# A change to a kernel

A Trainium2 kernel in raw Bass. Each change is traced through the code before it is run; then its result is given, and at the end why.

## The inputs

From the reference program:

~~~python
kernel_name = 'mk_flamingo_gated_d1_seqx_r8_0289f3'
~~~

The reference program's inputs, by name, type and shape:

~~~text
x: float32 [32, 64, 512]
ctx_4096: float32 [32, 64, 512]
fside_Bx32xSxS2_0: float32 [32, 32, 64, 64]
mask_BxSxS2_bk0: bool [32, 64, 64]
g_xattn: float32 [1]
g_ffn: float32 [1]
L0_xattn_Wq: float32 [512, 4096]
L0_xattn_Wk: float32 [512, 4096]
L0_xattn_Wv: float32 [512, 4096]
L0_xattn_Wo: float32 [4096, 512]
L0_ffn_weight: float32 [512, 512]
L0_ffn_bias: float32 [512]
L0_ffn_lora_A: float32 [3, 16, 512]
L0_ffn_lora_B: float32 [3, 512, 16]
L0_ffn_lora_start_indices: int32 [4]
~~~

## The kernel

This version passes the check below. Parts that the changes do not touch are left out, as marked.

~~~python
from contextlib import ExitStack
import numpy as np
import concourse.bass as bass
from concourse import mybir
F32 = mybir.dt.float32
F32R = mybir.dt.float32r
I32 = mybir.dt.int32
U8 = mybir.dt.uint8
ALU = mybir.AluOpType
ACT = mybir.ActivationFunctionType
X = mybir.AxisListType.X
P = 128
NB = 32
S = 64
D = 512
H = 32
DH = 128
NL = 3
R = 16
C = D // P
BLK = 512
BLOCKS = NB * S // BLK
PB = BLK // P
BATCHES = BLK // S
G = 4
GROUPS = BLOCKS * H // G
SLOTS = BLOCKS * H
LAST = SLOTS - 1
OT_BUFS = 5
BIAS_ROW = S
PAIR = 2 * P
SCALE = float(DH) ** -0.5
EPS = 1e-5
MASKED = -1e30
LEAD, FFN = 0, 1
FFN_SUMS, FFN_PIECES, FFN_TURNS, LORA, DENSE = (5, 6), (7, 8, 11, 12), (9, 10, 13, 14), (15, 16), (17, 18, 19, 20)
X_LOAD, LEAD_SUMS, LEAD_PIECES, LEAD_TURNS = 21, (22, 25), (23, 24, 27, 28), (25, 26, 29, 30)
LORA_PIECES = (5, 6)
def turn_at(n):
    b, s = divmod(n, H)
    if n < SLOTS and b > 0 and s in FFN_TURNS:
        return FFN, b - 1, FFN_TURNS.index(s)
    if n < SLOTS and b < BLOCKS - 1 and s in LEAD_TURNS:
        return LEAD, b + 1, LEAD_TURNS.index(s)
    return None
def sums_at(n):
    b, s = divmod(n, H)
    if n < SLOTS and b > 0 and s in FFN_SUMS:
        return FFN, b - 1, FFN_SUMS.index(s)
    if n < SLOTS and b < BLOCKS - 1 and s in LEAD_SUMS:
        return LEAD, b + 1, LEAD_SUMS.index(s)
    return None
def lora_at(n):
    b, s = divmod(n, H)
    return (b - 1, LORA.index(s)) if n < SLOTS and b > 0 and s in LORA else None
def dense_at(n):
    b, s = divmod(n, H)
    return (b - 1, DENSE.index(s)) if n < SLOTS and b > 0 and s in DENSE else None
def piece_at(n):
    b, s = divmod(n, H)
    if n < SLOTS and b == 0 and s in LORA_PIECES:
        return 2 + LORA_PIECES.index(s), "lora", LORA_PIECES.index(s)
    if n < SLOTS and b > 0 and s in FFN_PIECES:
        return 8 * b + FFN_PIECES.index(s), "dense", FFN_PIECES.index(s)
    if n < SLOTS and b < BLOCKS - 1 and s in LEAD_PIECES:
        return 8 * b + 4 + LEAD_PIECES.index(s), "context", LEAD_PIECES.index(s)
    return None
PIECES = 28
def run(norm, b):
    if norm == LEAD:
        return max(2 * b - 1, 0)
    return 2 * b + 2 if b < BLOCKS - 1 else 2 * BLOCKS - 1
def values_at(n):
    if n % G == G - 1 and n < LAST:
        return n // G + 1, (0, 1)
    if n % G == 0 and 0 < n < SLOTS:
        return n // G, (2, 3)
    return None
def output_at(n):
    if n % G in (1, 2) and n > G and n < SLOTS:
        return n // G - 1, (0, 1) if n % G == 1 else (2, 3)
    return None
# ... lines 83 to 95 left out
FIRST_JOBS = [("v", 0, t) for t in range(PB)] + [("turn", LEAD, 0, t) for t in range(PB)]
LAST_JOBS = ([("o", GROUPS - 1, t) for t in range(PB)] + [("turn", FFN, BLOCKS - 1, t) for t in range(PB)]
             + [("lora", BLOCKS - 1, p) for p in range(2)] + [("dense", BLOCKS - 1, t) for t in range(PB)])
ALL_JOBS = FIRST_JOBS + [j for n in range(SLOTS) for j in jobs_in(n)] + LAST_JOBS
NUMBER = {j: i for i, j in enumerate(ALL_JOBS)}
ROUNDED = {}
for _j in ALL_JOBS:
    if _j[0] in ("v", "turn"):
        ROUNDED[_j] = len(ROUNDED) + 1
def raw_count(n):
    return n if n <= LAST - 3 else n - 2
def flamingo_block(nc, x, ctxt, pair_bias, mask, wq, wk, wv, wo, g_xattn, g_ffn, wf, fbias, lora_a, lora_b,
                   lora_starts, lora_const, out):
    with ExitStack() as ctx:
        def sb(name, shape, dt=F32):
            return ctx.enter_context(nc.sbuf_tensor(name, shape, dt))
        def two(name, shape):
            return [sb(f"{name}_{p}", shape, F32R) for p in ("hi", "lo")]
        def pb(name):
            return ctx.enter_context(nc.psum_tensor(name, [P, 512], F32))
        def sem(name):
            return ctx.enter_context(nc.semaphore(name))
        xt = [two(f"xt{i}", [P, C, BLK]) for i in range(2)]
        ct = [two(f"ct{i}", [P, C, BLK]) for i in range(2)]
        acc = [sb(f"acc{i}", [P, PB, D]) for i in range(2)]
        raw_q, raw_k = sb("raw_q", [P, C, DH]), sb("raw_k", [P, C, DH])
        raw_vo = [sb(f"raw_vo{i}", [P, 512]) for i in range(2)]
        q_w, k_w = two("wq", [P, C, DH]), two("wk", [P, C, DH])
        v_w, o_w = two("wv", [P, C, G * DH]), two("wo", [P, G, D])
        qt = two("qt", [P, BLK])
        kt = sb("kt", [P, PB, 2, P], F32R)
        v = two("v", [P, 3, PB, G * DH // 2])
        ot = [two(f"ot{i}", [P, BLK]) for i in range(OT_BUFS)]
        pt = sb("pt", [P, PB, 2, P], F32R)
        raw_bias = [sb(f"raw_bias{i}", [P, 2, PB, S]) for i in range(2)]
        score = sb("score", [P, PB, S])
        attn = sb("attn", [P, BLK])
        prob = sb("prob", [P, PB, S])
# ... lines 134 to 140 left out
        row_kept = sb("row_kept", [P, BLOCKS * PB])
        a_w, b_w = two("a", [P, C, P]), two("b", [P, D])
        lora_u = sb("lora_u", [P, PAIR])
        stage = [sb(f"stage{i}", [P, 512]) for i in range(2)]
# ... lines 145 to 162 left out
        s_two = ctx.enter_context(nc.psum_tensor("s_two", [P, PB, 2, P], F32))
        pv_two = ctx.enter_context(nc.psum_tensor("pv_two", [P, PB, 2, P], F32))
        turned = pv_two[:, 0, :, :].rearrange("p a (c s) -> p (a c) s", s=S)
        raw_q_in, raw_k_in, mask_in, gate_in, g1_in, starts_in, const_in = (
            sem(f"{m}_in") for m in ("raw_q", "raw_k", "mask", "gate", "g1", "starts", "const"))
        raw_vo_in, stage_in, bias_in, lead_ct_in = (
            [sem(f"{m}_in{i}") for i in range(2)] for m in ("raw_vo", "stage", "bias", "lead_ct"))
        x_in, lead_wv_in, stored = ([sem(f"{m}{i}") for i in range(PB)] for m in ("x_in", "lead_wv_in", "stored"))
        q_ps, k_ps, s_ps, pv_ps, vo_ps = (sem(f"{m}_ps") for m in ("q", "k", "s", "pv", "vo"))
        q_hi, k_hi, vo_hi, pt_hi, ot_hi, wq_hi, wk_hi, wv_hi, wo_hi, stage_hi, lead_ct_hi, lora_hi = (
            sem(f"{m}_hi") for m in ("q", "k", "vo", "pt", "ot", "wq", "wk", "wv", "wo", "stage", "lead_ct", "lora"))
        q_lo, k_lo, pt_lo, ot_lo, wq_lo, wk_lo, wv_lo, wo_lo, stage_lo, lead_ct_lo, lora_lo = (
            sem(f"{m}_lo") for m in ("q", "k", "pt", "ot", "wq", "wk", "wv", "wo", "stage", "lead_ct", "lora"))
        vo_free, ot_b, ot_sum, acc_done = sem("vo_free"), sem("ot_b"), sem("ot_sum"), sem("acc_done")
        gate_done, exp_done, var_done, pow_done, bias_done = (
            sem(f"{m}_done") for m in ("gate", "exp", "var", "pow", "bias"))
        score_b_done, score_done, max_done, shift_done, sum_done, inv_done, rscale_done, prob_done = (
            sem(f"{m}_done") for m in ("score_b", "score", "max", "shift", "sum", "inv", "rscale", "prob"))
        stats_done, aggr_done, rstd_done, xn_done = (
            sem(f"{m}_done") for m in ("stats", "aggr", "rstd", "xn"))
        ident_done, zero_done, seg_done, mask_done, kept_done, half_done, row_done, pt_zero, square_done, turn_done = (
            sem(f"{m}_done") for m in ("ident", "zero", "seg", "mask", "kept", "half", "row", "pt_zero", "square", "turn"))
        def parts(pair, *at):
            return [p[at] for p in pair]
        def cols(i, n):
            return slice(i * n, (i + 1) * n)
        def by(bank, n):
            return bank[:, :].rearrange("p (a b) -> p a b", a=n)
        def flat(t):
            return t.rearrange("p a b -> p (a b)")
        def f32(part):
            return part.bitcast(F32)
        def v_at(part, g, t):
            return v[part][:, 0:g % 2 + 2:g % 2 + 1, t, :]
        def wait(eng, done, count):
            if count > 0:
                eng.wait_ge(done, count)
        def bank_of(job):
            return vo_bank[NUMBER[job] % 2]
        def k_part(part):
            return kt[:, :, part, :]
        def mm3(pe, to, left, right, first, last):
            pe.matmul(to, left[0], right[0], start=first, stop=False)
            pe.matmul(to, left[0], right[1], start=False, stop=False)
            return pe.matmul(to, left[1], right[0], start=False, stop=last)
        def both(pe, to, left, right):
            pe.matmul(to, left[0], right, start=True, stop=False)
            return pe.matmul(to[:, 0, :], left[1], right[:, 0], start=False, stop=True)
        block = ctx.enter_context(nc.Block())
        @block.sync
        def _(sp):
            def load(to, src, done):
                sp.dma_start(to, src).then_inc(done, 16)
            def head(m):
                wait(sp, wq_lo, m)
                load(flat(raw_q[:, :, :]), wq[m % H], raw_q_in)
                wait(sp, wk_lo, m)
                load(flat(raw_k[:, :, :]), wk[m % H], raw_k_in)
            def raw_pair(n):
                i, g = n % G, n // G
                for k in range(2):
                    if i in (1, 2) and g + 1 < GROUPS:
                        piece = 2 * (i - 1) + k
                        wait(sp, wo_lo, G * (g - 1) + 2 + k + 1 if i == 1 else 0)
                        wait(sp, wv_lo, G * (g + 1) + k + 1 if i == 2 else 0)
                        load(raw_vo[k][:, :], wv[C * ((g + 1) % (H // G)) + piece], raw_vo_in[k])
                    elif i == G - 1 and n < SLOTS:
                        wait(sp, wv_lo, min(G * (g + 1) + 2 + k + 1, G * GROUPS))
                        wait(sp, wo_lo, G * (g - 1) + 2 + k + 1)
                        load(raw_vo[k][:, :], wo[(G * g + k) % H], raw_vo_in[k])
                    elif i == 0 and n > 0:
                        sp.wait_ge(wo_lo, G * (g - 1) + k + 1)
                        load(raw_vo[k][:, :], wo[(G * (g - 1) + 2 + k) % H], raw_vo_in[k])
            def bias(m):
                wait(sp, score_b_done, 2 * m - 2)
                load(raw_bias[m % 2][:, :, :, :].rearrange("p a b c -> p (a b c)"), pair_bias[m], bias_in[m % 2])
            def piece(z):
                if z >= PIECES:
                    return
                b, s = divmod(z, 8)
                to, done = stage[z % 2], stage_in[z % 2]
                wait(sp, stage_lo, z - 1 if z >= 4 else 0)
                if z == 2:
                    sp.wait_ge(zero_done, 1)
                    sp.dma_start(by(to, C)[:, :, 0:NL * R], lora_a).then_inc(done, 16)
                elif z == 3:
                    sp.wait_ge(zero_done, 2)
                    sp.dma_start(to[0:NL * R, :], lora_b).then_inc(done, 16)
                    sp.dma_start(to[BIAS_ROW:BIAS_ROW + 1, :], fbias).then_inc(done, 16)
                elif s < 4:
                    load(to[:, :], wf[s], done)
                else:
                    load(to[:, :], ctxt[C * (b + 1) + s - 4], done)
            def store(b, t):
                sp.wait_ge(vo_free, NUMBER["dense", b, t] + 1)
                sp.dma_start(out[PB * b + t], acc[b % 2][:, t, :]).then_inc(stored[t], 16)
            for c in range(2):
                load(xn[c][:, :], ctxt[c], lead_ct_in[c])
                load(acc[0][:, c, :], x[c], x_in[c])
            for c in range(2):
                load(stage[c][:, :], ctxt[2 + c], stage_in[c])
                load(acc[0][:, 2 + c, :], x[2 + c], x_in[2 + c])
            sp.dma_start(mask_u8[:, :, :], mask).then_inc(mask_in, 16)
            bias(0)
            bias(1)
            head(1)
            raw_pair(1)
            piece(2)
            piece(3)
            for n in range(SLOTS):
                b, s = divmod(n, H)
                if n + 2 < SLOTS:
                    head(n + 2)
                if n % 2 == 0 and 2 <= n < SLOTS - 2:
                    bias(n // 2 + 1)
                if n > 0:
                    raw_pair(n + 1)
                at = piece_at(n)
                if at:
                    piece(at[0] + 2)
                if dense_at(n):
                    store(*dense_at(n))
                if s == X_LOAD and b < BLOCKS - 1:
                    if b == 0:
                        sp.wait_ge(wv_lo, C)
                    for t in range(PB):
                        wait(sp, stored[t], 16 * b)
                        load(acc[(b + 1) % 2][:, t, :], x[PB * (b + 1) + t], x_in[t])
            for t in range(PB):
                store(BLOCKS - 1, t)
            for t in range(PB):
                sp.wait_ge(stored[t], 16 * BLOCKS)
        @block.tensor
        def _(pe):
            def queries(n):
                b = n // H
                if n % H == 0:
                    pe.wait_ge(vo_free, NUMBER["turn", LEAD, b, PB - 1] + 1)
                pe.wait_ge(wq_lo, n + 1)
                wait(pe, q_lo, n)
                for c in range(C):
                    mm = mm3(pe, q_bank[:, :], parts(q_w, slice(None), c, slice(None)),
                             parts(xt[b % 2], slice(None), c, slice(None)), c == 0, c == C - 1)
                mm.then_inc(q_ps, 1)
            def keys(n):
                b = n // H
                pe.wait_ge(wk_lo, n + 1)
                wait(pe, k_lo, n)
                for c in range(C):
                    mm = mm3(pe, k_bank[:, :], parts(k_w, slice(None), c, slice(None)),
                             parts(ct[b % 2], slice(None), c, slice(None)), c == 0, c == C - 1)
                mm.then_inc(k_ps, 1)
            def context_ready(b):
                if b == 0:
                    pe.wait_ge(lead_ct_lo, 2)
                    pe.wait_ge(stage_lo, 2)
                else:
                    pe.wait_ge(stage_lo, 8 * b)
            def values(g, t):
                job, b = ("v", g, t), g // (H // G)
                if t == 0:
                    pe.wait_ge(wv_lo, C * (g + 1))
                    if g % (H // G) == 0:
                        context_ready(b)
                wait(pe, vo_free, NUMBER[job] - 1)
                for c in range(C):
                    mm = mm3(pe, bank_of(job)[:, :], parts(ct[b % 2], slice(None), c, cols(t, P)),
                             parts(v_w, slice(None), c, slice(None)), c == 0, c == C - 1)
                mm.then_inc(vo_ps, 1)
            def output(g, t):
                job = ("o", g, t)
                if t == 0:
                    pe.wait_ge(ot_lo, G * (g + 1))
                    pe.wait_ge(wo_lo, G * (g + 1))
                wait(pe, vo_free, NUMBER[job] - 1)
                for h in range(G):
                    mm = mm3(pe, bank_of(job)[:, :], parts(ot[(G * g + h) % OT_BUFS], slice(None), cols(t, P)),
                             parts(o_w, slice(None), h, slice(None)), h == 0, h == G - 1)
                mm.then_inc(vo_ps, 1)
            def main_job(n, k):
                if values_at(n):
                    g, tiles = values_at(n)
                    values(g, tiles[k])
                elif output_at(n):
                    g, tiles = output_at(n)
                    output(g, tiles[k])
            def scores(n):
                pe.wait_ge(q_lo, n + 1)
                pe.wait_ge(k_lo, n + 1)
                wait(pe, score_done, n)
                for m in range(PB):
                    mm = both(pe, s_two[:, m, :, :], parts(qt, slice(None), cols(m, P)), kt[:, m, :, :])
                mm.then_inc(s_ps, 1)
            def attention(n):
                g, h = divmod(n, G)
                pe.wait_ge(vo_free, NUMBER["v", g, PB - 1] + 1)
                pe.wait_ge(pt_lo, n + 1)
                wait(pe, ot_sum, n)
                for t in range(PB):
                    mm = both(pe, pv_two[:, t, :, :], parts(v, slice(None), h // 2 * (1 + g % 2), t, cols(h % 2, DH)), pt[:, t, :, :])
                mm.then_inc(pv_ps, 1)
            def turn(norm, b, t):
                job = ("turn", norm, b, t)
                pe.wait_ge(xn_done, PB * run(norm, b) + t + 1)
                wait(pe, vo_free, NUMBER[job] - 1)
                for c in range(C):
                    mm = pe.transpose(bank_of(job)[:, cols(c, P)], xn[t % 2][:, cols(c, P)], ident[:, :])
                mm.then_inc(vo_ps, 1)
            def lora_inner(b, p):
                job = ("lora", b, p)
                wait(pe, vo_free, max(NUMBER[job] - 1, NUMBER["turn", FFN, b, 2 * p + 1] + 1))
                if b == 0:
                    pe.wait_ge(stage_lo, 4)
                for c in range(C):
                    mm = mm3(pe, bank_of(job)[:, 0:PAIR], parts(a_w, slice(None), c, slice(None)),
                             parts(xt[b % 2], slice(None), c, cols(p, PAIR)), c == 0, c == C - 1)
                mm.then_inc(vo_ps, 1)
            def dense(b, t):
                job = ("dense", b, t)
                if t == 0:
                    pe.wait_ge(stage_lo, 8 * min(b + 1, BLOCKS - 1) + C)
                wait(pe, vo_free, NUMBER[job] - 1)
                f_w = ct[0 if b == BLOCKS - 1 else b % 2]
                for c in range(C):
                    mm3(pe, bank_of(job)[:, :], parts(xt[b % 2], slice(None), c, cols(t, P)),
                        parts(f_w, slice(None), c, slice(None)), c == 0, False)
                pe.wait_ge(lora_lo, 2 * b + t // 2 + 1)
                mm3(pe, bank_of(job)[:, :], parts(lo_t, slice(None), t // 2, cols(t % 2, P)),
                    parts(b_w, slice(None), slice(None)), False, True).then_inc(vo_ps, 1)
            def slot(n):
                if n > 0:
                    queries(n)
                    keys(n)
                    main_job(n, 0)
                    main_job(n, 1)
                if turn_at(n):
                    turn(*turn_at(n))
                if lora_at(n):
                    lora_inner(*lora_at(n))
                if dense_at(n):
                    dense(*dense_at(n))
                scores(n)
                if n > 0:
                    attention(n - 1)
# ... lines 407 to 413 left out
            for n in range(SLOTS):
                slot(n)
            attention(LAST)
            for t in range(PB):
                output(GROUPS - 1, t)
            for t in range(PB):
                turn(FFN, BLOCKS - 1, t)
            for p in range(2):
                lora_inner(BLOCKS - 1, p)
            for t in range(PB):
                dense(BLOCKS - 1, t)
        @block.scalar
        def _(act):
            def hi(to, src, done, func=ACT.Copy):
                act.activation(to, src, func).then_inc(done, 1)
            def weights_q(m):
                act.wait_ge(raw_q_in, 16 * (m + 1))
                wait(act, q_ps, m)
                hi(q_w[0][:, :, :], raw_q[:, :, :], wq_hi)
            def weights_k(m):
                act.wait_ge(raw_k_in, 16 * (m + 1))
                wait(act, k_ps, m)
                hi(k_w[0][:, :, :], raw_k[:, :, :], wk_hi)
            def weights_vo(n):
                i, g = n % G, n // G
                for k in range(2):
                    if i in (1, 2) and g + 1 < GROUPS:
                        act.wait_ge(raw_vo_in[k], 16 * raw_count(n))
                        act.wait_ge(vo_ps, NUMBER["v", g, PB - 1] + 1)
                        hi(v_w[0][:, 2 * (i - 1) + k, :], raw_vo[k][:, :], wv_hi)
                    elif i == G - 1 or (i == 0 and n > 0):
                        of = g if i == G - 1 else g - 1
                        act.wait_ge(raw_vo_in[k], 16 * raw_count(n))
                        if of > 0:
                            act.wait_ge(vo_ps, NUMBER["o", of - 1, PB - 1] + 1)
                        hi(o_w[0][:, k if i == G - 1 else 2 + k, :], raw_vo[k][:, :], wo_hi)
            def queries(n):
                wait(act, s_ps, n)
                act.wait_ge(q_ps, n + 1)
                hi(qt[0][:, :], q_bank[:, :], q_hi)
            def keys(n):
                wait(act, s_ps, n)
                act.wait_ge(k_ps, n + 1)
                hi(k_part(0), by(k_bank, PB), k_hi)
            def values(g, t):
                job = ("v", g, t)
                wait(act, pv_ps, G * (g - 1) + 2)
                act.wait_ge(vo_ps, NUMBER[job] + 1)
                hi(v_at(0, g, t), by(bank_of(job), 2), vo_hi)
            def main_job(n, k):
                if values_at(n):
                    g, tiles = values_at(n)
                    values(g, tiles[k])
            def probabilities(n):
                if n == 0:
                    act.wait_ge(pt_zero, PB)
                wait(act, pv_ps, n)
                act.wait_ge(turn_done, n + 1)
                for r in range(2):
                    rows = cols(r, S)
                    last = act.activation(pt[rows, :, 0, rows], turned[rows, :, :], ACT.Copy)
                last.then_inc(pt_hi, 1)
            def attention_half(n):
                wait(act, ot_lo, n)
                act.wait_ge(pv_ps, n + 1)
                act.activation(by(attn, PB), pv_two[:, :, 1, :], ACT.Copy).then_inc(ot_b, 1)
            def attention(n):
                if n >= OT_BUFS:
                    act.wait_ge(vo_ps, NUMBER["o", (n - OT_BUFS) // G, PB - 1] + 1)
                act.wait_ge(ot_sum, n + 1)
                hi(ot[n % OT_BUFS][0][:, :], attn[:, :], ot_hi)
            def exps(n):
                wait(act, turn_done, n)
                act.wait_ge(shift_done, n + 1)
                hi(prob[:, :, :], score[:, :, :], exp_done, ACT.Exp)
            def turn(norm, b, t):
                job = ("turn", norm, b, t)
                act.wait_ge(vo_ps, NUMBER[job] + 1)
                hi(xt[b % 2][0][:, :, cols(t, P)], by(bank_of(job), C), vo_hi)
            def piece(n):
                z, what, c = piece_at(n)
                b = n // H
                act.wait_ge(stage_in[z % 2], 16 * (z // 2 + 1 + (z % 2 if z >= 3 else 0)))
                if what == "lora":
                    to = a_w[0][:, :, :] if c == 0 else b_w[0][:, :]
                    hi(to, by(stage[0], C) if c == 0 else stage[1][:, :], stage_hi)
                elif what == "dense":
                    hi(ct[(b - 1) % 2][0][:, c, :], stage[z % 2][:, :], stage_hi)
                else:
                    if b > 0 and c == 0:
                        act.wait_ge(vo_ps, NUMBER["dense", b - 1, PB - 1] + 1)
                    hi(ct[(b + 1) % 2][0][:, c, :], stage[z % 2][:, :], stage_hi)
            def lora(b, p):
                act.wait_ge(vo_free, NUMBER["lora", b, p] + 1)
                hi(lo_t[0][:, p, :], lora_u[:, :], lora_hi)
            def slot(n):
                if n > 0:
                    queries(n)
                if n < LAST:
                    weights_q(n + 1)
                weights_vo(n)
                if n > 0:
                    keys(n)
                if n < LAST:
                    weights_k(n + 1)
                if n > 0:
                    probabilities(n - 1)
                if piece_at(n):
                    piece(n)
                if n > 0:
                    main_job(n, 0)
                    main_job(n, 1)
                if turn_at(n):
                    turn(*turn_at(n))
                if lora_at(n):
                    lora(*lora_at(n))
                if n > 0:
                    attention_half(n - 1)
                exps(n)
                if n > 0:
                    attention(n - 1)
            def load(to, src, done):
                act.dma_start(to, src).then_inc(done, 16)
            for c in range(C):
# ... lines 538 to 544 left out
            for c in range(C):
# ... lines 546 to 551 left out
                act.wait_ge(lead_wv_in[c], 16)
                hi(v_w[0][:, c, :], acc[1][:, c, :], wv_hi)
            weights_k(0)
            weights_q(0)
# ... lines 556 to 558 left out
            for t in range(PB):
                values(0, t)
            keys(0)
            for t in range(PB):
                turn(LEAD, 0, t)
            queries(0)
            for n in range(SLOTS):
                slot(n)
            probabilities(LAST)
            weights_vo(SLOTS)
            attention_half(LAST)
            attention(LAST)
            for t in range(PB):
                turn(FFN, BLOCKS - 1, t)
            for p in range(2):
                lora(BLOCKS - 1, p)
        @block.vector
        def _(dve):
            def lo(to, src, of, done):
                dve.tensor_tensor(to, src, f32(of), ALU.subtract).then_inc(done, 1)
            def queries(n):
                dve.wait_ge(q_hi, n + 1)
                lo(qt[1][:, :], q_bank[:, :], qt[0][:, :], q_lo)
            def keys(n):
                dve.wait_ge(k_hi, n + 1)
                lo(k_part(1), by(k_bank, PB), k_part(0), k_lo)
            def weights_o(n, k):
                i, g = n % G, n // G
                if i == G - 1:
                    dve.wait_ge(wo_hi, G * g + k + 1)
                    lo(o_w[1][:, k, :], raw_vo[k][:, :], o_w[0][:, k, :], wo_lo)
                elif i == 0 and n > 0:
                    dve.wait_ge(wo_hi, G * (g - 1) + 2 + k + 1)
                    lo(o_w[1][:, 2 + k, :], raw_vo[k][:, :], o_w[0][:, 2 + k, :], wo_lo)
            def values(g, t):
                job = ("v", g, t)
                dve.wait_ge(vo_hi, ROUNDED[job])
                lo(v_at(1, g, t), by(bank_of(job), 2), v_at(0, g, t), vo_free)
            def output(g, t):
                job, b = ("o", g, t), g // (H // G)
                dve.wait_ge(vo_ps, NUMBER[job] + 1)
                if g % (H // G) > 0:
                    dve.wait_ge(vo_free, NUMBER["o", g - 1, t] + 1)
                dve.tensor_tensor(acc[b % 2][:, t, :], bank_of(job)[:, :], acc[b % 2][:, t, :],
                                  ALU.add).then_inc(vo_free, 1)
            def main_job(n, k):
                if values_at(n):
                    g, tiles = values_at(n)
                    values(g, tiles[k])
                elif output_at(n):
                    g, tiles = output_at(n)
                    output(g, tiles[k])
            def transposes(n):
                dve.wait_ge(prob_done, n + 1)
                dve.transpose(turned[:, :, :], prob[:, :, :]).then_inc(square_done, 1)
                dve.wait_ge(square_done, n + 1)
                for a in range(2):
                    for i in range(2):
                        of, to = cols(2 * a + i, S // 2), cols(2 * a + 1 - i, S // 2)
                        last = dve.transpose(turned[to, :, cols(i, S // 2)], prob[of, :, cols(1 - i, S // 2)])
                last.then_inc(turn_done, 1)
            def rest_of_probabilities(n):
                dve.wait_ge(pt_hi, n + 1)
                for r in range(2):
                    rows = cols(r, S)
                    last = dve.tensor_tensor(pt[rows, :, 1, rows], turned[rows, :, :], f32(pt[rows, :, 0, rows]),
                                             ALU.subtract)
                last.then_inc(pt_lo, 1)
            def scores(n):
                m = n // 2
                dve.wait_ge(bias_done, n + 1)
                wait(dve, exp_done, n)
                dve.wait_ge(s_ps, n + 1)
                for part, plus, done in ((1, raw_bias[m % 2][:, n % 2, :, :], score_b_done),
# ... lines 633 to 641 left out
            def attention(n):
                dve.wait_ge(ot_b, n + 1)
                dve.tensor_tensor(by(attn, PB), pv_two[:, :, 0, :], by(attn, PB), ALU.add).then_inc(ot_sum, 1)
            def row_scales(n):
                dve.wait_ge(exp_done, n + 1)
                dve.tensor_reduce(row_sum[:, :], prob[:, :, :], X, ALU.add).then_inc(sum_done, 1)
                dve.wait_ge(sum_done, n + 1)
                dve.reciprocal(row_inv[:, :], row_sum[:, :]).then_inc(inv_done, 1)
            def statistics(norm, b, pair):
                r, tiles = run(norm, b), (2 * pair, 2 * pair + 1)
                for t in tiles:
                    if norm == LEAD:
                        dve.wait_ge(x_in[t], 16 * (b + 1))
                    else:
                        dve.wait_ge(vo_free, NUMBER["o", H // G * (b + 1) - 1, t] + 1)
                    dve.bn_stats(stats[:, t, :], acc[b % 2][:, t, :]).then_inc(stats_done, 1)
                dve.wait_ge(stats_done, PB * r + 2 * pair + 2)
                for t in tiles:
                    dve.bn_aggr(mean_var[:, t, :], stats[:, t, :]).then_inc(aggr_done, 1)
            def normalise(norm, b, t):
                r = run(norm, b)
                dve.wait_ge(rstd_done, 2 * r + t // 2 + 1)
                if t >= 2:
                    dve.wait_ge(vo_ps, NUMBER["turn", norm, b, t - 2] + 1)
                elif r > 0:
                    before = [job for job in ALL_JOBS if job[0] == "turn" and run(job[1], job[2]) == r - 1]
                    dve.wait_ge(vo_ps, NUMBER[before[t + 2]] + 1)
                dve.tensor_scalar(xn[t % 2][:, :], acc[b % 2][:, t, :], mean_var[:, t, 0:1], rstd[:, t:t + 1],
                                  ALU.subtract, ALU.mult).then_inc(xn_done, 1)
            def turn(norm, b, t):
                job, at = ("turn", norm, b, t), (slice(None), slice(None), cols(t, P))
                dve.wait_ge(vo_hi, ROUNDED[job])
                lo(xt[b % 2][1][at], by(bank_of(job), C), xt[b % 2][0][at], vo_free)
            def lora_gate(b, p):
                job, rows = ("lora", b, p), slice(0, S)
                dve.wait_ge(vo_ps, NUMBER[job] + 1)
                dve.wait_ge(seg_done, 2 * NL + 3)
                dve.wait_ge(row_done, 2)
                wait(dve, lora_lo, 2 * b + p)
                batches = use[rows, cols(2 * b + p, PAIR // S)]
                dve.tensor_tensor(lora_u[rows, :].rearrange("p (b s) -> p b s", s=S),
                                  bank_of(job)[rows, 0:PAIR].rearrange("p (b s) -> p b s", s=S),
                                  batches.unsqueeze(2).to_broadcast([S, PAIR // S, S]), ALU.mult).then_inc(vo_free, 1)
            def lora_rest(b, p):
                dve.wait_ge(lora_hi, 2 * b + p + 1)
                lo(lo_t[1][:, p, :], lora_u[:, :], lo_t[0][:, p, :], lora_lo)
            def dense(b, t):
                job = ("dense", b, t)
                dve.wait_ge(vo_ps, NUMBER[job] + 1)
                dve.tensor_tensor(acc[b % 2][:, t, :], bank_of(job)[:, :], acc[b % 2][:, t, :],
                                  ALU.add).then_inc(vo_free, 1)
# ... lines 693 to 714 left out
            def slot(n):
                if n > 0:
                    queries(n)
                    weights_o(n, 0)
                    transposes(n - 1)
                    keys(n)
                    rest_of_probabilities(n - 1)
                    weights_o(n, 1)
                if sums_at(n):
                    statistics(*sums_at(n))
                if turn_at(n):
                    normalise(*turn_at(n))
                if n > 0:
                    main_job(n, 0)
                    main_job(n, 1)
                if turn_at(n):
                    turn(*turn_at(n))
                if lora_at(n):
                    lora_gate(*lora_at(n))
                if dense_at(n):
                    dense(*dense_at(n))
                scores(n)
                if n > 0:
                    attention(n - 1)
                if lora_at(n):
                    lora_rest(*lora_at(n))
                row_scales(n)
# ... lines 742 to 762 left out
            queries(0)
            dve.wait_ge(mask_in, 16)
            dve.tensor_reduce(row_kept[:, :], mask_u8[:, :, :], X, ALU.max).then_inc(kept_done, 1)
            dve.wait_ge(kept_done, 1)
            constants()
            for n in range(SLOTS):
                slot(n)
            transposes(LAST)
            rest_of_probabilities(LAST)
            weights_o(SLOTS, 0)
            weights_o(SLOTS, 1)
            attention(LAST)
            for pair in range(2):
                output(GROUPS - 1, 2 * pair)
                output(GROUPS - 1, 2 * pair + 1)
                statistics(FFN, BLOCKS - 1, pair)
            normalise(FFN, BLOCKS - 1, 0)
            normalise(FFN, BLOCKS - 1, 1)
            for t in range(PB):
                turn(FFN, BLOCKS - 1, t)
# ... lines 783 to 790 left out
        def _(pool):
            def lo(to, src, of, done):
                pool.tensor_tensor(to, src, f32(of), ALU.subtract).then_inc(done, 1)
            def weights_q(m):
                pool.wait_ge(wq_hi, m + 1)
                lo(q_w[1][:, :, :], raw_q[:, :, :], q_w[0][:, :, :], wq_lo)
            def weights_k(m):
                pool.wait_ge(wk_hi, m + 1)
                lo(k_w[1][:, :, :], raw_k[:, :, :], k_w[0][:, :, :], wk_lo)
            def weights_v(n):
                i, g = n % G, n // G
                if i in (1, 2) and g + 1 < GROUPS:
                    for k in range(2):
                        c = 2 * (i - 1) + k
                        pool.wait_ge(wv_hi, C * (g + 1) + c + 1)
                        lo(v_w[1][:, c, :], raw_vo[k][:, :], v_w[0][:, c, :], wv_lo)
            def deviations(norm, b, pair):
                r, at = run(norm, b), (slice(None), cols(pair, 2))
                pool.wait_ge(half_done, 1)
                pool.wait_ge(aggr_done, PB * r + 2 * pair + 2)
                pool.tensor_scalar(var_eps[at], mean_var[:, cols(pair, 2), 1], EPS, None, ALU.add).then_inc(var_done, 1)
                pool.wait_ge(var_done, 2 * r + pair + 1)
                if norm == LEAD:
                    pool.tensor_tensor(rstd[at], var_eps[at], minus_half[at], ALU.pow).then_inc(rstd_done, 1)
                else:
                    pool.tensor_tensor(rstd[at], var_eps[at], minus_half[at], ALU.pow).then_inc(pow_done, 1)
                    pool.wait_ge(pow_done, 2 * b + pair + 1)
                    pool.tensor_scalar(rstd[at], rstd[at], gate[:, 1:2], None, ALU.mult).then_inc(rstd_done, 1)
            def masks(b):
                pool.tensor_scalar(mask_add[:, :, :], mask_u8[:, cols(b, PB), :], -1.0, -MASKED, ALU.add,
                                   ALU.mult).then_inc(mask_done, 1)
                pool.wait_ge(mask_done, b + 1)
            def add_bias(n):
                m = n // 2
                at = raw_bias[m % 2][:, n % 2, :, :]
                pool.wait_ge(bias_in[m % 2], 16 * (m // 2 + 1))
                pool.tensor_tensor(at, at, mask_add[:, :, :], ALU.add).then_inc(bias_done, 1)
            def piece(n):
                z, what, c = piece_at(n)
                b = n // H
                pool.wait_ge(stage_hi, z + 1)
                if what == "lora":
                    if c == 0:
                        lo(a_w[1][:, :, :], by(stage[0], C), a_w[0][:, :, :], stage_lo)
                    else:
                        lo(b_w[1][:, :], stage[1][:, :], b_w[0][:, :], stage_lo)
                else:
                    to = ct[(b - 1) % 2] if what == "dense" else ct[(b + 1) % 2]
                    lo(to[1][:, c, :], stage[z % 2][:, :], to[0][:, c, :], stage_lo)
            def rest_of_probabilities(n):
                pool.wait_ge(pt_hi, n + 1)
                for r in range(2):
                    rows = cols(r, S)
                    last = pool.tensor_tensor(pt[rows, :, 1, rows], turned[rows, :, :], f32(pt[rows, :, 0, rows]),
                                              ALU.subtract)
                last.then_inc(pt_lo, 1)
            def shift(n):
                pool.wait_ge(max_done, n + 1)
                pool.tensor_tensor(score[:, :, :], score[:, :, :],
                                   row_max[:, :].unsqueeze(2).to_broadcast([P, PB, S]),
                                   ALU.subtract).then_inc(shift_done, 1)
            def attention(n):
                pool.wait_ge(ot_hi, n + 1)
                lo(ot[n % OT_BUFS][1][:, :], attn[:, :], ot[n % OT_BUFS][0][:, :], ot_lo)
            def probabilities(n):
                pool.wait_ge(kept_done, 2)
                pool.wait_ge(inv_done, n + 1)
                pool.tensor_tensor(row_scale[:, :], row_inv[:, :], kept_gate[:, cols(n // H, PB)],
                                   ALU.mult).then_inc(rscale_done, 1)
                pool.wait_ge(rscale_done, n + 1)
                pool.tensor_tensor(prob[:, :, :], prob[:, :, :],
                                   row_scale[:, :].unsqueeze(2).to_broadcast([P, PB, S]), ALU.mult).then_inc(prob_done, 1)
            def slot(n):
                if n % H == 0:
                    masks(n // H)
                add_bias(n)
                if n < LAST:
                    weights_q(n + 1)
                    weights_k(n + 1)
                weights_v(n)
                if piece_at(n):
                    piece(n)
                if sums_at(n):
                    deviations(*sums_at(n))
                shift(n)
                if n > 0:
                    attention(n - 1)
                probabilities(n)
# ... lines 879 to 895 left out
_OUTS = [((NB, S, D), "float32")]
def kernel(**inputs):
# ... lines 898 to 902 left out
    def by_head(w):
        return w.reshape(C, P, H, DH).transpose(2, 1, 0, 3).reshape(H, P, C * DH)
    bias = a["fside_Bx32xSxS2_0"].reshape(BLOCKS, PB, 2, H // 2, 2, S, S)
    mask = a["mask_BxSxS2_bk0"].reshape(BLOCKS, PB, 2, S, S)
    arrays = {
# ... lines 908 to 922 left out
        "lora_const": _np.concatenate([_np.tile(_np.arange(NB, dtype=_np.float32), (P, 1)),
# ... lines 924 to 927 left out
    args = [nc.dram_tensor(k, v.shape, _mybir.dt.from_np(v.dtype), kind="ExternalInput").ap()
            for k, v in arrays.items()]
    args.append(nc.dram_tensor("out_0", (BLOCKS * PB, P, D), _mybir.dt.float32, kind="ExternalOutput").ap())
# ... lines 931 to 934 left out
~~~

## The check

Each version is built for the chip and then run in the instruction-level simulator with its race detector on. The run must end, and the outputs must be finite and agree with the reference within bounds. A version can fail by a data race, a semaphore race, a deadlock, NaN or inf, wrong values, a read of memory that it has not written, or a refusal by the build. The simulator fills memory that was never written with NaN and refuses most reads of bytes that still belong to an earlier tile.

## Change 1, to the kernel above

~~~diff
--- before.py
+++ after.py
@@ -24,6 +24,7 @@
 BATCHES = BLK // S
 G = 4
 GROUPS = BLOCKS * H // G
+FIRST_GROUPS = H // G
 SLOTS = BLOCKS * H
 LAST = SLOTS - 1
 OT_BUFS = 5
@@ -103,7 +104,7 @@
     if _j[0] in ("v", "turn"):
         ROUNDED[_j] = len(ROUNDED) + 1
 def raw_count(n):
-    return n if n <= LAST - 3 else n - 2
+    return n if n <= H - G else n - 2
 def flamingo_block(nc, x, ctxt, pair_bias, mask, wq, wk, wv, wo, g_xattn, g_ffn, wf, fbias, lora_a, lora_b,
                    lora_starts, lora_const, out):
     with ExitStack() as ctx:
@@ -120,8 +121,14 @@
         acc = [sb(f"acc{i}", [P, PB, D]) for i in range(2)]
         raw_q, raw_k = sb("raw_q", [P, C, DH]), sb("raw_k", [P, C, DH])
         raw_vo = [sb(f"raw_vo{i}", [P, 512]) for i in range(2)]
-        q_w, k_w = two("wq", [P, C, DH]), two("wk", [P, C, DH])
-        v_w, o_w = two("wv", [P, C, G * DH]), two("wo", [P, G, D])
+        q_both, k_both = (sb(f"w{m}", [P, 2, C, DH], F32R) for m in "qk")
+        v_both, o_both = sb("wv", [P, C, 2, G * DH], F32R), sb("wo", [P, G, 2, D], F32R)
+        q_w, k_w = ([both[:, p, :, :] for p in range(2)] for both in (q_both, k_both))
+        v_w, o_w = ([both[:, :, p, :] for p in range(2)] for both in (v_both, o_both))
+        wq_split, wk_split = (nc.dram_tensor(f"w{m}_split", [H, P, 2 * C * DH], F32, kind="Internal").ap()
+                              for m in "qk")
+        wv_split, wo_split = (nc.dram_tensor(f"w{m}_split", [FIRST_GROUPS * G, P, 2 * D], F32, kind="Internal").ap()
+                              for m in "vo")
         qt = two("qt", [P, BLK])
         kt = sb("kt", [P, PB, 2, P], F32R)
         v = two("v", [P, 3, PB, G * DH // 2])
@@ -173,6 +180,8 @@
             sem(f"{m}_hi") for m in ("q", "k", "vo", "pt", "ot", "wq", "wk", "wv", "wo", "stage", "lead_ct", "lora"))
         q_lo, k_lo, pt_lo, ot_lo, wq_lo, wk_lo, wv_lo, wo_lo, stage_lo, lead_ct_lo, lora_lo = (
             sem(f"{m}_lo") for m in ("q", "k", "pt", "ot", "wq", "wk", "wv", "wo", "stage", "lead_ct", "lora"))
+        wq_saved, wk_saved, wv_saved, wo_saved, wq_back, wk_back, wv_back, wo_back = (
+            sem(f"w{m}_{w}") for w in ("saved", "back") for m in "qkvo")
         vo_free, ot_b, ot_sum, acc_done = sem("vo_free"), sem("ot_b"), sem("ot_sum"), sem("acc_done")
         gate_done, exp_done, var_done, pow_done, bias_done = (
             sem(f"{m}_done") for m in ("gate", "exp", "var", "pow", "bias"))
@@ -213,26 +222,66 @@
         def _(sp):
             def load(to, src, done):
                 sp.dma_start(to, src).then_inc(done, 16)
+            def all_of(both):
+                return f32(both[:, :, :, :].rearrange("p a b c -> p (a b c)"))
             def head(m):
-                wait(sp, wq_lo, m)
-                load(flat(raw_q[:, :, :]), wq[m % H], raw_q_in)
-                wait(sp, wk_lo, m)
-                load(flat(raw_k[:, :, :]), wk[m % H], raw_k_in)
+                if 2 <= m <= H:
+                    sp.wait_ge(wq_lo, m)
+                    load(wq_split[m - 1], all_of(q_both), wq_saved)
+                if m < H:
+                    load(flat(raw_q[:, :, :]), wq[m], raw_q_in)
+                if 2 <= m <= H:
+                    sp.wait_ge(wk_lo, m)
+                    load(wk_split[m - 1], all_of(k_both), wk_saved)
+                if m < H:
+                    load(flat(raw_k[:, :, :]), wk[m], raw_k_in)
+            def head_back(n):
+                if n == H:
+                    sp.wait_ge(wq_saved, 16 * H)
+                    sp.wait_ge(wk_saved, 16 * H)
+                sp.wait_ge(q_ps, n)
+                load(all_of(q_both), wq_split[n % H], wq_back)
+                sp.wait_ge(k_ps, n)
+                load(all_of(k_both), wk_split[n % H], wk_back)
+            def save_pair(n):
+                i, g = n % G, n // G
+                for k in range(2):
+                    if i in (1, 2) and g + 1 < FIRST_GROUPS:
+                        c = 2 * (i - 1) + k
+                        sp.wait_ge(wv_lo, C * (g + 1) + c + 1)
+                        load(wv_split[C * (g + 1) + c], f32(flat(v_both[:, c, :, :])), wv_saved)
+                    elif i in (G - 1, 0) and 0 < n <= H:
+                        of, h = (g, k) if i == G - 1 else (g - 1, 2 + k)
+                        sp.wait_ge(wo_lo, G * of + h + 1)
+                        load(wo_split[G * of + h], f32(flat(o_both[:, h, :, :])), wo_saved)
+            def pair_back(n):
+                i, g = n % G, n // G
+                for k in range(2):
+                    if i in (1, 2) and FIRST_GROUPS <= g + 1 < GROUPS:
+                        c = 2 * (i - 1) + k
+                        sp.wait_ge(wv_saved, 16 * C * FIRST_GROUPS)
+                        sp.wait_ge(vo_ps, NUMBER["v", g, PB - 1] + 1)
+                        load(f32(flat(v_both[:, c, :, :])), wv_split[C * ((g + 1) % FIRST_GROUPS) + c], wv_back)
+                    elif i in (G - 1, 0) and n > H:
+                        of, h = (g, k) if i == G - 1 else (g - 1, 2 + k)
+                        sp.wait_ge(wo_saved, 16 * G * FIRST_GROUPS)
+                        sp.wait_ge(vo_ps, NUMBER["o", of - 1, PB - 1] + 1)
+                        load(f32(flat(o_both[:, h, :, :])), wo_split[G * (of % FIRST_GROUPS) + h], wo_back)
             def raw_pair(n):
                 i, g = n % G, n // G
                 for k in range(2):
-                    if i in (1, 2) and g + 1 < GROUPS:
+                    if i in (1, 2) and g + 1 < FIRST_GROUPS:
                         piece = 2 * (i - 1) + k
                         wait(sp, wo_lo, G * (g - 1) + 2 + k + 1 if i == 1 else 0)
                         wait(sp, wv_lo, G * (g + 1) + k + 1 if i == 2 else 0)
-                        load(raw_vo[k][:, :], wv[C * ((g + 1) % (H // G)) + piece], raw_vo_in[k])
-                    elif i == G - 1 and n < SLOTS:
-                        wait(sp, wv_lo, min(G * (g + 1) + 2 + k + 1, G * GROUPS))
+                        load(raw_vo[k][:, :], wv[C * (g + 1) + piece], raw_vo_in[k])
+                    elif i == G - 1 and n < H:
+                        wait(sp, wv_lo, min(G * (g + 1) + 2 + k + 1, G * FIRST_GROUPS))
                         wait(sp, wo_lo, G * (g - 1) + 2 + k + 1)
-                        load(raw_vo[k][:, :], wo[(G * g + k) % H], raw_vo_in[k])
-                    elif i == 0 and n > 0:
+                        load(raw_vo[k][:, :], wo[G * g + k], raw_vo_in[k])
+                    elif i == 0 and 0 < n <= H:
                         sp.wait_ge(wo_lo, G * (g - 1) + k + 1)
-                        load(raw_vo[k][:, :], wo[(G * (g - 1) + 2 + k) % H], raw_vo_in[k])
+                        load(raw_vo[k][:, :], wo[G * (g - 1) + 2 + k], raw_vo_in[k])
             def bias(m):
                 wait(sp, score_b_done, 2 * m - 2)
                 load(raw_bias[m % 2][:, :, :, :].rearrange("p a b c -> p (a b c)"), pair_bias[m], bias_in[m % 2])
@@ -269,10 +318,22 @@
             raw_pair(1)
             piece(2)
             piece(3)
+            sp.wait_ge(wq_lo, 1)
+            load(wq_split[0], all_of(q_both), wq_saved)
+            sp.wait_ge(wk_lo, 1)
+            load(wk_split[0], all_of(k_both), wk_saved)
+            sp.wait_ge(wv_lo, C)
+            for c in range(C):
+                load(wv_split[c], f32(flat(v_both[:, c, :, :])), wv_saved)
             for n in range(SLOTS):
                 b, s = divmod(n, H)
-                if n + 2 < SLOTS:
+                if n > 0:
+                    save_pair(n - 1)
+                if n + 2 <= H:
                     head(n + 2)
+                if H <= n + 1 < SLOTS:
+                    head_back(n + 1)
+                    pair_back(n)
                 if n % 2 == 0 and 2 <= n < SLOTS - 2:
                     bias(n // 2 + 1)
                 if n > 0:
@@ -298,7 +359,10 @@
                 b = n // H
                 if n % H == 0:
                     pe.wait_ge(vo_free, NUMBER["turn", LEAD, b, PB - 1] + 1)
-                pe.wait_ge(wq_lo, n + 1)
+                if n < H:
+                    pe.wait_ge(wq_lo, n + 1)
+                else:
+                    pe.wait_ge(wq_back, 16 * (n - H + 1))
                 wait(pe, q_lo, n)
                 for c in range(C):
                     mm = mm3(pe, q_bank[:, :], parts(q_w, slice(None), c, slice(None)),
@@ -306,7 +370,10 @@
                 mm.then_inc(q_ps, 1)
             def keys(n):
                 b = n // H
-                pe.wait_ge(wk_lo, n + 1)
+                if n < H:
+                    pe.wait_ge(wk_lo, n + 1)
+                else:
+                    pe.wait_ge(wk_back, 16 * (n - H + 1))
                 wait(pe, k_lo, n)
                 for c in range(C):
                     mm = mm3(pe, k_bank[:, :], parts(k_w, slice(None), c, slice(None)),
@@ -321,7 +388,10 @@
             def values(g, t):
                 job, b = ("v", g, t), g // (H // G)
                 if t == 0:
-                    pe.wait_ge(wv_lo, C * (g + 1))
+                    if g < FIRST_GROUPS:
+                        pe.wait_ge(wv_lo, C * (g + 1))
+                    else:
+                        pe.wait_ge(wv_back, 16 * C * (g - FIRST_GROUPS + 1))
                     if g % (H // G) == 0:
                         context_ready(b)
                 wait(pe, vo_free, NUMBER[job] - 1)
@@ -333,7 +403,10 @@
                 job = ("o", g, t)
                 if t == 0:
                     pe.wait_ge(ot_lo, G * (g + 1))
-                    pe.wait_ge(wo_lo, G * (g + 1))
+                    if g < FIRST_GROUPS:
+                        pe.wait_ge(wo_lo, G * (g + 1))
+                    else:
+                        pe.wait_ge(wo_back, 16 * G * (g - FIRST_GROUPS + 1))
                 wait(pe, vo_free, NUMBER[job] - 1)
                 for h in range(G):
                     mm = mm3(pe, bank_of(job)[:, :], parts(ot[(G * g + h) % OT_BUFS], slice(None), cols(t, P)),
@@ -429,20 +502,24 @@
             def weights_q(m):
                 act.wait_ge(raw_q_in, 16 * (m + 1))
                 wait(act, q_ps, m)
+                wait(act, wq_saved, 16 * m)
                 hi(q_w[0][:, :, :], raw_q[:, :, :], wq_hi)
             def weights_k(m):
                 act.wait_ge(raw_k_in, 16 * (m + 1))
                 wait(act, k_ps, m)
+                wait(act, wk_saved, 16 * m)
                 hi(k_w[0][:, :, :], raw_k[:, :, :], wk_hi)
             def weights_vo(n):
                 i, g = n % G, n // G
                 for k in range(2):
-                    if i in (1, 2) and g + 1 < GROUPS:
+                    if i in (1, 2) and g + 1 < FIRST_GROUPS:
+                        act.wait_ge(wv_saved, 16 * C * (g + 1))
                         act.wait_ge(raw_vo_in[k], 16 * raw_count(n))
                         act.wait_ge(vo_ps, NUMBER["v", g, PB - 1] + 1)
                         hi(v_w[0][:, 2 * (i - 1) + k, :], raw_vo[k][:, :], wv_hi)
-                    elif i == G - 1 or (i == 0 and n > 0):
+                    elif i in (G - 1, 0) and 0 < n <= H:
                         of = g if i == G - 1 else g - 1
+                        wait(act, wo_saved, 16 * G * of)
                         act.wait_ge(raw_vo_in[k], 16 * raw_count(n))
                         if of > 0:
                             act.wait_ge(vo_ps, NUMBER["o", of - 1, PB - 1] + 1)
@@ -509,12 +586,12 @@
             def slot(n):
                 if n > 0:
                     queries(n)
-                if n < LAST:
+                if n + 1 < H:
                     weights_q(n + 1)
                 weights_vo(n)
                 if n > 0:
                     keys(n)
-                if n < LAST:
+                if n + 1 < H:
                     weights_k(n + 1)
                 if n > 0:
                     probabilities(n - 1)
@@ -565,7 +642,6 @@
             for n in range(SLOTS):
                 slot(n)
             probabilities(LAST)
-            weights_vo(SLOTS)
             attention_half(LAST)
             attention(LAST)
             for t in range(PB):
@@ -584,10 +660,10 @@
                 lo(k_part(1), by(k_bank, PB), k_part(0), k_lo)
             def weights_o(n, k):
                 i, g = n % G, n // G
-                if i == G - 1:
+                if i == G - 1 and n < H:
                     dve.wait_ge(wo_hi, G * g + k + 1)
                     lo(o_w[1][:, k, :], raw_vo[k][:, :], o_w[0][:, k, :], wo_lo)
-                elif i == 0 and n > 0:
+                elif i == 0 and 0 < n <= H:
                     dve.wait_ge(wo_hi, G * (g - 1) + 2 + k + 1)
                     lo(o_w[1][:, 2 + k, :], raw_vo[k][:, :], o_w[0][:, 2 + k, :], wo_lo)
             def values(g, t):
@@ -769,8 +845,6 @@
                 slot(n)
             transposes(LAST)
             rest_of_probabilities(LAST)
-            weights_o(SLOTS, 0)
-            weights_o(SLOTS, 1)
             attention(LAST)
             for pair in range(2):
                 output(GROUPS - 1, 2 * pair)
@@ -799,7 +873,7 @@
                 lo(k_w[1][:, :, :], raw_k[:, :, :], k_w[0][:, :, :], wk_lo)
             def weights_v(n):
                 i, g = n % G, n // G
-                if i in (1, 2) and g + 1 < GROUPS:
+                if i in (1, 2) and g + 1 < FIRST_GROUPS:
                     for k in range(2):
                         c = 2 * (i - 1) + k
                         pool.wait_ge(wv_hi, C * (g + 1) + c + 1)
@@ -864,7 +938,7 @@
                 if n % H == 0:
                     masks(n // H)
                 add_bias(n)
-                if n < LAST:
+                if n + 1 < H:
                     weights_q(n + 1)
                     weights_k(n + 1)
                 weights_v(n)
~~~

### Trace

1. The hunks in order.
- Constants: `FIRST_GROUPS = H // G` = 8. `raw_count` now switches at `n <= H - G` = 28.
- Buffers: `q_both`, `k_both`, `v_both` and `o_both` replace eight tensors of the same total size. Four Internal DRAM tensors `w?_split` are new.
- Semaphores: `w?_saved` and `w?_back` are new, eight in all.
- SP: `head` rewritten; `head_back`, `save_pair` and `pair_back` new; `raw_pair` cut to the first block.
- SP preamble and loop: saves of head 0 and group 0, and calls to the new functions.
- PE: `queries`, `keys`, `values` and `output` wait on `*_back` from slot 32 or group 8 on.
- ACT: waits on `*_saved`; weight work ends with block 0; `weights_vo(SLOTS)` removed.
- DVE and Pool: weight splits end with block 0; the two tail `weights_o(SLOTS, k)` removed.

2. Constants by hand: BLOCKS = 32·64/512 = 4, SLOTS = 128, LAST = 127, GROUPS = 32. `raw_pair(n)` makes one load per k for n = 1..28, none for 29 and 30 (g = 7, g+1 = 8 is not below 8), then loads at 31 and 32. The counts are 28, 29 at n = 31 and 30 at n = 32. `raw_count(31)` = 29 and `raw_count(32)` = 30, so this closes.

3. Operands and views. `q_both[:, p, :, :]` leaves an AP [P, C, DH]. `parts` indexes it with `(slice, c, slice)`, which fits. `v_both[:, :, p, :]` gives [P, C, 512], and `parts(v_w, slice, c, slice)` fits too. `flat(v_both[:, c, :, :])` is [P, 1024], equal to `2 * D` in `wv_split`. `all_of(q_both)` is [P, 2·4·128] = 1024, equal to `2 * C * DH`. The DMAs move F32 to F32 through the bitcast, so there is no cast on SP. Dim 0 stays the partition. SBUF use does not grow.

4. `head(m)` and the first trip. The old lines were `wait(sp, wq_lo, m)` then `load(flat(raw_q[:, :, :]), wq[m % H], raw_q_in)`. In the new text the wait sits under `if 2 <= m <= H:`, and the load sits under `if m < H:`. The preamble still calls `head(1)`: no hunk touches that line. For m = 1 the first condition is false, so SP issues the load of `wq[1]` into `raw_q` with no wait. The same holds for `raw_k`, whose `wait(sp, wk_lo, 1)` is gone.

5. Does an earlier SP wait cover it? Before `head(1)` SP issues the `xn`, `acc[0]` and `stage` loads, the mask load, `bias(0)` and `bias(1)`. `bias(m)` waits for `2 * m - 2`, which is -2 and 0, and `wait` skips counts that are not above 0. So SP has waited on nothing. The new `sp.wait_ge(wq_lo, 1)` comes after `piece(3)`, later on the queue than the load.

6. Who uses `raw_q` for head 0? ACT `weights_q(0)` waits `raw_q_in >= 16` and reads `raw_q[:, :, :]`; Pool `weights_q(0)` waits `wq_hi >= 1` and reads `raw_q` again, then increments `wq_lo`. SP never loads `wq[0]`, as its whole preamble is printed. In the old code `head(1)` needed `wq_lo >= 1`, hence `raw_q_in >= 16` from another load. That load therefore stands in left-out lines on another queue (the ACT block defines a `load` right before them). Its exact line is not needed: its existence follows from the old waits.

7. Result of steps 4 to 6. The load of `wq[1]` into `raw_q` is unordered with the load of `wq[0]`, with ACT's read and with Pool's read. The Trainium skill, in its DMA page, says nothing orders DMAs across the engines except a completion semaphore wait. Two increments of `raw_q_in` are also in flight together, so `raw_q_in >= 16` can be met by a mix. The memory conflict on `raw_q` and `raw_k` exists on every schedule, at the kernel's start.

8. Saves of q. Head m-1 is saved after `wq_lo >= m`, and ACT overwrites only after `wait(act, wq_saved, 16 * m)`. SP at slot n runs `head(n + 2)`: for n = 0 it saves index 1, for n = 30 index 31. With index 0 from the preamble the total is 32·16 = 512, and `head_back(32)` waits `16 * H` = 512. This matches.

9. Saves of v and o. For v: 4 in the preamble, then g = 0..6 give 28, total 32; the wait is `16 * C * FIRST_GROUPS` = 512. For o: `save_pair` covers n = 3..32, giving 8·4 = 32 saves, also 512. ACT's `wo_saved >= 16 * G * of` precedes its overwrites for the next group. Closed.

10. Does every later group get its v weights back? `values_at(31)` gives g = 8, so PE waits `wv_back >= 16 * 4 * 1` = 64 in slot 31. `pair_back` would load group 8 at n = 29 and n = 30 (i = 1, 2, g = 7, `FIRST_GROUPS <= g + 1`). Its only call is under `if H <= n + 1 < SLOTS:`, so the first trip is n = 31. There i = 3 and `n > H` is false, so nothing is loaded. At n = 32 SP runs `head_back(33)` and waits `q_ps >= 33`, while PE stands in slot 31 before `queries(32)`. Neither moves: a certain hang at the end of block 0, if the run got that far.

11. The end has the same shape. The o pieces of group 31 belong to n = 127 and n = 128, but `n + 1 < SLOTS` stops at n = 126, so `output(31, 0)` would lack two pairs. This is later than step 10.

12. The back loads themselves: `head_back(33)` overwrites `q_both` after `q_ps >= 33`, which itself needs `wq_back >= 16`, so one load is in flight per semaphore. The removed tail calls `weights_vo(SLOTS)` and `weights_o(SLOTS, k)` have no remaining waits on `wo_lo` beyond 32. Both are sound.

13. Weighing. Two faults are certain: the unguarded overwrite of `raw_q` and `raw_k` in the preamble, and the missing reload of group 8 at slot 31. The first is met tens of slots earlier, and the race detector is on. The mixed increments on `raw_q_in` are a second face of the same fault, but a DMA's bytes are written before its increment. The forecast is a data race on the raw weight buffers, with the hang behind it.

Verdict before the run: it fails with a data race (chance of passing: 2 in 100).

### Result

The version failed with a data race.

~~~text
RaceCondition: Single-core race (core 0)
WRITE(raw_q) without proper synchronization with prior op WRITE(raw_q) that updates raw_q_in to 16, but this WRITE only waited on raw_q_in >= 0. Both are SDMA packets (numbered per (queue, engine) ring, over the whole run, in the order their producers registered them): prior is packets on HWDGE queue of Activation (qActDynamicHW) engines 0,1,2,3,4,5,6,7,8,9,10,11,12,13,14,15 (#5 on engine 0); current is packets on HWDGE queue of SP (qSPDynamicHW) engines 0,1,2,3,4,5,6,7,8,9,10,11,12,13,14,15 (#11 on engine 0): different DMA queues, and nothing but a waited semaphore orders packets across queue [cut]
Prior Instruction I-12093 : ACT DMACopy out=[dt.float32@raw_q_set:[[512, 128], [1, 512]]] in=[dt.float32@in_wq_set:[[512, 128], [1, 512]]] queue=qActDynamicHW mode=Copy oob_is_err=True cce_op=AluOpType.bypass single_packet=False ant_dge_precooked=True  update:S[raw_q_in]+=16
Current Instruction I-63 :  SP DMACopy out=[dt.float32@raw_q_set:[[512, 128], [1, 512]]] in=[dt.float32@in_wq_set+65536:[[512, 128], [1, 512]]] queue=qSPDynamicHW mode=Copy oob_is_err=True cce_op=AluOpType.bypass single_packet=False ant_dge_precooked=True  update:S[raw_q_in]+=16
~~~

## Trying a fix

Step 4 names the fault: `head(1)` loads with no wait, so SP's I-63 "only waited on raw_q_in >= 0" against ACT's I-12093. A repair restores that wait for `raw_q` and `raw_k`, and supplies the missing reloads of steps 10 and 11.

~~~diff
--- before.py
+++ after.py
@@ -226,11 +226,11 @@
                 return f32(both[:, :, :, :].rearrange("p a b c -> p (a b c)"))
             def head(m):
-                if 2 <= m <= H:
-                    sp.wait_ge(wq_lo, m)
+                sp.wait_ge(wq_lo, m)
+                if m >= 2:
                     load(wq_split[m - 1], all_of(q_both), wq_saved)
                 if m < H:
                     load(flat(raw_q[:, :, :]), wq[m], raw_q_in)
-                if 2 <= m <= H:
-                    sp.wait_ge(wk_lo, m)
+                sp.wait_ge(wk_lo, m)
+                if m >= 2:
                     load(wk_split[m - 1], all_of(k_both), wk_saved)
                 if m < H:
@@ -334,5 +334,5 @@
                 if H <= n + 1 < SLOTS:
                     head_back(n + 1)
-                    pair_back(n)
+                pair_back(n)
                 if n % 2 == 0 and 2 <= n < SLOTS - 2:
                     bias(n // 2 + 1)
@@ -350,4 +350,5 @@
                         wait(sp, stored[t], 16 * b)
                         load(acc[(b + 1) % 2][:, t, :], x[PB * (b + 1) + t], x_in[t])
+            pair_back(SLOTS)
             for t in range(PB):
                 store(BLOCKS - 1, t)
~~~

`wq_lo >= 1` and `wk_lo >= 1` order the loads for head 1 after Pool's last raw reads. `pair_back` now runs at 29, 30, 127 and 128, giving 24 groups of four loads to both `wv_back` and `wo_back`, or 1536 each. Its waits name jobs of earlier slots, so no new cycle appears. The risk left is a conflict in left-out lines or in the reload path, which the first run never reached. Chance of passing: 85 in 100.

The patched version passed the check.

The run confirms that with all three hunks the version ends, race-free in the simulator and with outputs in bounds; it was not run on a chip. It does not prove the `raw_k` lines or the reload hunks one by one. The patch cures the fault and gives up only the early issue of head 1's raw loads and of the loads behind them in SP's preamble, which the original lacked too. The preamble's `sp.wait_ge(wq_lo, 1)` and `sp.wait_ge(wk_lo, 1)` are now redundant. That Pool does head 0's split rests on left-out lines.

## Why change 1 failed

The old `wait(sp, wq_lo, m)` and `wait(sp, wk_lo, m)` protected these loads: for m = 1 they implied that head 0's data had landed and had been split. The deciding rule comes from the message and from the Trainium skill's DMA page: only a waited semaphore that shows the earlier DMA complete orders a DMA of the SP queue after one of the ACT queue.

A chip could be harmed too: head 0 could be split from wq[1]'s data or a mixture, and the shared semaphore could pass 16 early. `raw_k` has the same shape; the message does not name it, so a race there is likely.

The trace in hindsight. The forecast was right, and by the real cause. Steps 4 and 5 decided it. Step 6 inferred head 0's load from left-out lines, and the message confirms it as an ACT DMA; Pool's split of head 0 stayed an inference. The words of step 12, "one load is in flight per semaphore", hold for `wq_back` and `wk_back` only. Several loads can be in flight on `wv_back` and `wo_back`; that is safe because PE waits for the full count of the group, and the next group's loads wait for the jobs that read this one.

Recounted, these hold: 28, 29 and 30 raw loads, 32 saves giving 512, and `wv_back >= 64` in slot 31.

The second fault, the missing reloads in steps 10 and 11, was never run by itself. The code supports it: n = 29 and 30 are excluded by `H <= n + 1`. The patched version does not have it: `pair_back(n)` runs every slot, and `pair_back(SLOTS)` supplies the last two o pieces.

To carry over. When a guard around a wait and a save is narrowed while the load beside it keeps a wider guard, run every call by hand, preamble calls included. For each index let through only by the wider guard, find the wait that stands before the load on the same queue, or show that no earlier access to the load's destination can still be open.
